# A change to a kernel

A Trainium2 kernel in raw Bass. Each change is traced through the code before it is run; then its result is given, and at the end why.

## The inputs

From the reference program:

~~~python
kernel_name = 'mk_seq_preln_d2_jaxref_r8_19a43b'
~~~

The reference program's inputs, by name, type and shape:

~~~text
L0_attn_x: float32 [1, 2048, 128]
L0_attn_Wq: float32 [128, 128]
L0_attn_Wk: float32 [128, 128]
L0_attn_Wv: float32 [128, 128]
L0_attn_Wproj: float32 [128, 128]
L0_attn_alpha_raw: float32 [16]
L0_attn_beta_raw: float32 [16]
L0_ffn_gate_w: float32 [8, 128]
L0_ffn_w1: float32 [8, 128, 256]
L0_ffn_w2: float32 [8, 256, 128]
L0_ffn_w3: float32 [8, 128, 256]
L1_attn_Wq: float32 [128, 1024]
L1_attn_bq: float32 [1024]
L1_attn_Wk: float32 [128, 64]
L1_attn_bk: float32 [64]
L1_attn_Wv: float32 [128, 64]
L1_attn_bv: float32 [64]
L1_attn_Wo: float32 [1024, 128]
L1_attn_bo: float32 [128]
L1_ffn_W1: float32 [128, 512]
L1_ffn_b1: float32 [512]
L1_ffn_W2: float32 [512, 128]
L1_ffn_b2: float32 [128]
~~~

## The kernel

This version passes the check below. Parts that the changes do not touch are left out, as marked.

~~~python
from contextlib import ExitStack
import concourse.bass as bass
from concourse import mybir
ALU = mybir.AluOpType
ACT = mybir.ActivationFunctionType
AX = mybir.AxisListType
F32 = mybir.dt.float32
F16 = mybir.dt.float16
P = 128
T = 2048
NT = T // P
NB = 4
BT = T // NB
TPB = NT // NB
HEADS = 16
DH = P // HEADS
SUB = NT
NSUB = T // SUB
RG = 4
NRG = NSUB // RG
SLOTS = 4
EXPERTS, HID, TOPK = 8, 256, 2
DK = 64
FF = 512
KT = T // P
QPIECE = 8
STEPS = KT // 2
MSPLIT = 64.0
EPS = 1e-5
MAX_CHUNKS = [2, 2, 3, 3, 3, 3, 0, 0]
FREE = {"y_ready": 2, "act1_ready": 2, "hid_ready": 2, "down_added": 3, "p_ready": 2, "pv_done": 4,
          "pool_acc": 7, "keysum_ready": 1, "mx_free": 2, "o_saved": 1, "wo_ready": 1, "wo_added": 1,
          "ff_ready": 4, "fo_added": 2, "m_psum": 16}
class Steps:
    def __init__(self, engine, sem):
        self.engine, self.sem, self.count = engine, sem, 0
    def __call__(self, instruction):
        instruction.then_inc(self.sem, 1)
        self.count = self.count + 1
        self.engine.wait_ge(self.sem, self.count)
def build(nc, io, out):
    with ExitStack() as ctx:
        def sb(name, shape, dt=F32, scope=ctx):
            return scope.enter_context(nc.sbuf_tensor(name, shape, dt))
        def sem(name):
            return ctx.enter_context(nc.semaphore(name))
        x = sb("x", [P, NT, P])
        xn = sb("xn", [P, NT, P])
        xnT = sb("xnT", [P, T])
# ... lines 50 to 54 left out
        ident = sb("ident", [P, P])
# ... lines 56 to 58 left out
        negmask = sb("negmask", [P, RG, P])
        eye4 = sb("eye4", [P, RG, P])
        ones = sb("ones", [P, 1])
        zeros16 = sb("zeros16", [DK, BT], F16)
        minus_half = sb("minus_half", [P, NT])
        earlier = sb("earlier", [P, EXPERTS, EXPERTS])
        wqkv = sb("wqkv", [P, 3 * P])
# ... lines 66 to 68 left out
        wq = sb("wq", [P, HEADS * DK])
        bq = sb("bq", [DK, HEADS])
# ... lines 71 to 90 left out
        sub = sa_("sub", [P, SLOTS, RG, 3 * P])
# ... lines 92 to 97 left out
        kprod = [kv[:, :, :],
                 sub[:, :, :, :].rearrange("p b g c -> p (b g c)")[:, 0:NT * 2 * P].rearrange("p (i c) -> p i c", i=NT)]
# ... lines 100 to 113 left out
        khh = sb("khh", [P, T], F16)
        klm = sb("klm", [DK + 2, T], F16)
        vt = sb("vt", [P, KT, DK])
        qhl = sb("qhl", [P, HEADS, BT], F16)
        qhm = sb("qhm", [DK + 2, HEADS, BT], F16)
        pr = sb("pr", [P, 4, 2, BT])
        acc = sb("acc", [P, 2, BT])
# ... lines 121 to 127 left out
        ps = ctx.enter_context(nc.psum_tensor("ps", [P, 8, BT], F32))
        def bank(b):
            return ps[:, b, :]
        MX, OB, SM = 4, 6, 7
        small16 = ps[:, SM, :].bitcast(F16)
        scratch = nc.dram_tensor("scratch", [T, 3 * P], F32, kind="Internal").ap()
        (x_in, w_in, consts, pool_step, dve_step, xn_ready, xnT_psum, xnT_ready, var_ready, rstd_ready,
         ab_exp, qkv_psum, qkv_ready, kss_ready, krn_ready, kn_ready, solved, scratch_out, qk_ready, qdots_ready,
         qprod_ready, qprod_used, kprod_ready, kk_summed, sub_zeroed, qo_psum, qo_sbuf, a_psum, a_masked, a_ready, m_psum, m_ready, y_psum, y_ready, proj_psum, x_added,
         gate_psum, shift_ready, gate_exp, up_psum, gt_psum, act1_ready, hid_ready, down_psum, down_added,
         kp_psum, kh_ready, kl_ready, vp_psum, v_ready, bo_added, q_psum, qh_ready, ql_ready, qm_copied,
         st_ready, p_ready, pv_done, pool_acc, keysum_ready, mx_ready, mx_free,
         max_step, rowmax_ready, tr_ready, t2_ready, o_saved, den_ready, den_read, wo_ready, wo_added,
         b2_added, ff_psum, ff_ready, fo_psum, fo_added, y_out, klm_ones) = (sem(n) for n in """
            x_in w_in consts pool_step dve_step xn_ready xnT_psum xnT_ready var_ready rstd_ready ab_exp
            qkv_psum qkv_ready kss_ready krn_ready kn_ready solved scratch_out qk_ready qdots_ready qprod_ready qprod_used kprod_ready kk_summed sub_zeroed qo_psum qo_sbuf a_psum
            a_masked a_ready m_psum m_ready y_psum y_ready proj_psum x_added gate_psum shift_ready gate_exp
            up_psum gt_psum act1_ready hid_ready down_psum down_added kp_psum kh_ready kl_ready vp_psum v_ready
            bo_added q_psum qh_ready ql_ready qm_copied st_ready p_ready pv_done pool_acc
            keysum_ready mx_ready mx_free max_step rowmax_ready tr_ready t2_ready o_saved den_ready den_read
            wo_ready wo_added b2_added ff_psum ff_ready fo_psum fo_added y_out klm_ones""".split())
        sub_in = [sem(f"sub_in{b}") for b in range(SLOTS)]
# ... lines 150 to 165 left out
        UP = 2 * NB
        NCH = TPB * NB
        ADDS = STEPS - 1
        def pieces(i):
            n = 1 + sum(-(-j // QPIECE) for j in range(1, i))
            return [(n + k, s, min(s + QPIECE, i)) for k, s in enumerate(range(0, i, QPIECE))]
        @block.sync
        def _(sp):
            sp.dma_start(x[:, :, :], xv).then_inc(x_in, 16)
            scr = scratch.rearrange("(p i) c -> p i c", p=P)
            for b in range(NB):
                rows = slice(TPB * b, TPB * (b + 1))
                sp.wait_ge(solved, TPB * (b + 1))
                sp.dma_start(scr[:, rows, :], ukk[:, rows, :, :].rearrange("p i a c -> p i (a c)")
                             ).then_inc(scratch_out, 16)
            sp.wait_ge(scratch_out, 16 * NB)
            sp.wait_ge(sub_zeroed, 1)
            groups = scratch.rearrange("(q g i) c -> q i g c", g=RG, i=SUB)
            with sp.Fori(0, NRG // SLOTS) as it:
# ... lines 185 to 190 left out
            def load_expert(e, s):
                loaded = ew_in[s]
                sp.dma_start(ew1[:, s, :], io["ew1"][bass.ds(e, 1)].rearrange("o d h -> (o d) h")).then_inc(loaded, 16)
                sp.dma_start(ew3[:, s, :], io["ew3"][bass.ds(e, 1)].rearrange("o d h -> (o d) h")).then_inc(loaded, 16)
                sp.dma_start(ew2[:, s, :, :],
                             io["ew2"][bass.ds(e, 1)].rearrange("o (j p) c -> (o p) j c", p=P)).then_inc(loaded, 16)
# ... lines 197 to 207 left out
        def _(pool):
            pool.sem_inc(pool_acc, FREE["pool_acc"])
# ... lines 210 to 223 left out
            for g in range(RG):
                nc.gpsimd.tensor_scalar(negmask[:, g, :], mask[:, :], -1.0, None, ALU.mult)
            nc.gpsimd.memset(ones[:, :], 1.0)
            nc.gpsimd.memset(zeros16[:, :], 0.0)
            nc.gpsimd.memset(yT[:, 0, :], 0.0)
            nc.gpsimd.memset(minus_half[:, :], -0.5)
            step(nc.gpsimd.memset(earlier[:, :, :], 1.0))
# ... lines 231 to 233 left out
            def rsqrt_rows(k):
                pool.wait_ge(var_ready, k)
                nc.gpsimd.tensor_tensor(rstd[:, :], var[:, :], minus_half[:, :],
                                        ALU.pow).then_inc(rstd_ready, 1)
            pool.wait_ge(consts, 1)
            rsqrt_rows(1)
            def query_keys(i):
                if i > 2:
                    pool.wait_ge(qdots_ready, i - 2)
                nc.gpsimd.tensor_tensor(qk[i % 2][:, 0:i, :], kaq[:, i, 1, :].unsqueeze(1).broadcast_to([P, i, P]),
                                        ukk[:, 0:i, 2, :], ALU.mult).then_inc(qk_ready, 1)
            def weigh_updates(i):
                pool.wait_ge(qdots_ready, i)
                pool.wait_ge(solved, i)
                for n, s0, s1 in pieces(i):
                    if n > 2:
                        pool.wait_ge(qprod_used, n - 2)
                    for a in range(2):
                        last = nc.gpsimd.tensor_tensor(
                            qprod[:, n % 2, 0:s1 - s0, a, :].rearrange("p s (h d) -> p s h d", d=DH),
                            ukk[:, s0:s1, a, :].rearrange("p s (h d) -> p s h d", d=DH),
                            qdots[:, i % 2, s0 * HEADS:s1 * HEADS].rearrange("p (s h) -> p s h", h=HEADS).unsqueeze(3)
                            .broadcast_to([P, s1 - s0, HEADS, DH]), ALU.mult)
                    last.then_inc(qprod_ready, 1)
            pool.wait_ge(kn_ready, 1)
            query_keys(1)
            for i in range(1, SUB):
                if i < SUB - 1:
                    query_keys(i + 1)
                weigh_updates(i)
            pool.wait_ge(solved, SUB)
            nc.gpsimd.memset(sub[:, :, :, :], 0.0).then_inc(sub_zeroed, 1)
            with pool.Fori(0, NRG // SLOTS) as it:
                for b in range(SLOTS):
                    pool.wait_ge(a_masked, (it * SLOTS + b) * 2 + 2)
                    nc.gpsimd.tensor_tensor(amat[:, b, :, :], amat[:, b, :, :], eye4[:, :, :],
                                            ALU.add).then_inc(a_ready, 1)
            rsqrt_rows(2)
            rsqrt_rows(3)
            pool.wait_ge(rstd_ready, 3)
            nc.gpsimd.memset(klm[DK:DK + 2, :], 1.0).then_inc(klm_ones, 1)
            pool.wait_ge(klm_ones, 1)
            nc.gpsimd.memset(klm[DK:DK + 1, :], MSPLIT).then_inc(klm_ones, 1)
            pool.wait_ge(klm_ones, 2)
            pool.wait_ge(xn_ready, 3 * NB)
            nc.gpsimd.tensor_tensor(x[:, :, :], x[:, :, :], bo[:, :].unsqueeze(1).broadcast_to([P, NT, P]),
                                    ALU.add).then_inc(bo_added, 1)
            with pool.Fori(0, NB) as qb:
                for h in range(HEADS):
                    pool.wait_ge(qh_ready, qb * HEADS + h + 1)
                    nc.gpsimd.tensor_tensor(qhm[0:DK, h, :], qhl[0:DK, h, :], zeros16[:, :],
                                            ALU.add).then_inc(qm_copied, 1)
                with pool.Fori(0, HEADS) as h:
                    u = qb * HEADS + h
                    for j in range(1, ADDS + 1):
                        pool.wait_ge(p_ready, u * STEPS + j + 1 + FREE["p_ready"])
                        if j == 1:
                            pool.wait_ge(keysum_ready, u + FREE["keysum_ready"])
                            first = pr[:, 0, :, :]
                        else:
                            pool.wait_ge(pool_acc, u * ADDS + j - 1 + FREE["pool_acc"])
                            first = acc[:, :, :]
                        nc.gpsimd.tensor_tensor(acc[:, :, :], first, pr[:, j % 4, :, :],
                                                ALU.add).then_inc(pool_acc, 1)
            rsqrt_rows(4)
            pool.wait_ge(xn_ready, 4 * NB)
            nc.gpsimd.tensor_tensor(x[:, :, :], x[:, :, :], b2[:, :].unsqueeze(1).broadcast_to([P, NT, P]),
                                    ALU.add).then_inc(b2_added, 1)
        @block.scalar
        def _(act):
            act.sem_inc(act1_ready, FREE["act1_ready"])
            act.sem_inc(p_ready, FREE["p_ready"])
# ... lines 306 to 311 left out
            def copy_xnT(k, b):
                act.wait_ge(xnT_psum, NB * (k - 1) + b + 1)
                nc.scalar.activation(xnT[:, BT * b:BT * (b + 1)], bank(b), ACT.Copy).then_inc(xnT_ready, 1)
# ... lines 315 to 322 left out
            for i in range(SUB):
                act.wait_ge(qo_psum, i + 1)
                if i > 0:
                    act.wait_ge(qprod_used, pieces(i)[-1][0])
                    nc.scalar.activation(yT[:, i, :], ps[:, 2 * (i % 2), 0:P], ACT.Copy)
                nc.scalar.activation(qT[:, i, :], ps[:, 2 * (i % 2) + 1, 0:P], ACT.Copy).then_inc(qo_sbuf, 1)
            for b in range(NB):
                copy_xnT(2, b)
            act.wait_ge(shift_ready, 1)
            nc.scalar.activation(probs[:, :, :], probs[:, :, :], ACT.Exp).then_inc(gate_exp, 1)
            with act.Fori(0, EXPERTS) as e:
                for n in range(UP):
                    act.wait_ge(up_psum, e * UP + n + 1)
                    act.wait_ge(hid_ready, e * UP + n - 1 + FREE["hid_ready"])
                    nc.scalar.activation(act1[:, n % 2, :], bank(2 * (n % 2)), ACT.Silu).then_inc(act1_ready, 1)
            for b in range(NB):
                copy_xnT(3, b)
            for b in range(NB):
                act.wait_ge(kp_psum, b + 1)
                nc.scalar.activation(khh[:, BT * b:BT * (b + 1)], bank(b), ACT.Identity,
                                     bias=bk2[:, 0:1]).then_inc(kh_ready, 1)
            def save_output(u):
                act.wait_ge(pv_done, (u + 1) * STEPS + FREE["pv_done"])
                act.wait_ge(wo_ready, u + FREE["wo_ready"])
                nc.scalar.activation(osb[:, :], bank(OB), ACT.Copy).then_inc(o_saved, 1)
            def exps(u, prev, nxt):
                for j in range(STEPS):
                    act.wait_ge(st_ready, u * STEPS + j + 1)
                    act.wait_ge(pv_done, u * STEPS + j - 3 + FREE["pv_done"])
                    if j < 4:
                        act.wait_ge(pool_acc, u * ADDS - 3 + j + FREE["pool_acc"])
                    else:
                        act.wait_ge(pool_acc, u * ADDS + max(1, j - 4) + FREE["pool_acc"])
                    nc.scalar.activation(pr[:, j % 4, :, :], ps[:, 2 * (j % 2):2 * (j % 2) + 2, :],
                                         ACT.Exp).then_inc(p_ready, 1)
                    if j == 0 and prev:
                        save_output(u - 1)
                if not nxt:
                    save_output(u)
            with act.Fori(0, NB) as qb:
                for k in range(HEADS // 2):
                    act.wait_ge(q_psum, qb * (HEADS // 2) + k + 1)
                    for half in range(2):
                        rows = slice(DK * half, DK * (half + 1))
                        h = 2 * k + half
                        nc.scalar.activation(qhl[0:DK, h, :], ps[rows, k % 4, :], ACT.Identity,
                                             bias=bq[:, h:h + 1]).then_inc(qh_ready, 1)
                exps(qb * HEADS, False, True)
                with act.Fori(1, HEADS - 1) as h:
                    exps(qb * HEADS + h, True, True)
                exps(qb * HEADS + HEADS - 1, True, False)
            for b in range(NB):
                copy_xnT(4, b)
            with act.Fori(0, NB // 2) as it:
                for s in range(2):
                    for j in range(FF // P):
                        act.wait_ge(ff_psum, (it * 2 + s) * (FF // P) + j + 1)
                        nc.scalar.activation(ffT[:, s, j, :], bank(j), ACT.Relu,
                                             bias=b1[:, j:j + 1]).then_inc(ff_ready, 1)
        @block.vector
        def _(dve):
            V = nc.vector
# ... lines 385 to 388 left out
            dve.sem_inc(mx_free, FREE["mx_free"])
# ... lines 390 to 392 left out
            def layernorm(k):
                step(V.tensor_reduce(row_sum[:, :], x[:, :, :], AX.X, ALU.add))
                step(V.tensor_scalar(mean[:, :], row_sum[:, :], 1.0 / P, None, ALU.mult))
                step(V.tensor_tensor(xn[:, :, :], x[:, :, :], mean[:, :].unsqueeze(2).broadcast_to([P, NT, P]),
                                     ALU.subtract))
                step(V.tensor_tensor(work[:, :, :], xn[:, :, :], xn[:, :, :], ALU.mult))
                step(V.tensor_reduce(row_sum[:, :], work[:, :, :], AX.X, ALU.add))
                V.tensor_scalar(var[:, :], row_sum[:, :], 1.0 / P, EPS, ALU.mult, ALU.add).then_inc(var_ready, 1)
                dve.wait_ge(rstd_ready, k)
                for b in range(NB):
                    t = slice(TPB * b, TPB * (b + 1))
                    V.tensor_tensor(xn[:, t, :], xn[:, t, :], rstd[:, t].unsqueeze(2).broadcast_to([P, TPB, P]),
                                    ALU.mult).then_inc(xn_ready, 1)
# ... lines 406 to 433 left out
            step(V.tensor_tensor(heads(kaq[:, :, 0, :]), heads(kn), per_head(ab[:, 0, :]), ALU.mult))
            V.tensor_copy(ukk[:, :, 1, :], kaq[:, :, 0, :]).then_inc(solved, 1)
            dve.wait_ge(solved, 1)
            def key_dots(i):
                row = kaq[:, i, 0, :].unsqueeze(1).broadcast_to([P, i, P])
                step(V.tensor_tensor(prod1[:, 0:i, :], row, ukk[:, 0:i, 2, :], ALU.mult))
                step(V.tensor_reduce(dots[:, 0:i * HEADS], prod1[:, 0:i, :].rearrange("p s (h d) -> p (s h) d", d=DH),
                                     AX.X, ALU.add))
            def products(i, s0, s1):
                for a in range(2):
                    last = V.tensor_tensor(heads(kprod[i % 2][:, s0:s1, a * P:(a + 1) * P]),
                                           heads(ukk[:, s0:s1, a, :]),
                                           dots[:, s0 * HEADS:s1 * HEADS].rearrange("p (s h) -> p s h", h=HEADS)
                                           .unsqueeze(3).broadcast_to([P, s1 - s0, HEADS, DH]), ALU.mult)
                last.then_inc(kprod_ready, 1)
            key_dots(1)
            for i in range(1, SUB):
# ... lines 451 to 454 left out
                V.tensor_reduce(qdots[:, i % 2, 0:i * HEADS],
                                qk[i % 2][:, 0:i, :].rearrange("p s (h d) -> p (s h) d", d=DH), AX.X,
                                ALU.add).then_inc(qdots_ready, 1)
                if i < SUB - 1:
                    dve.wait_ge(kprod_ready, 2 * i - 1)
                    key_dots(i + 1)
                    products(i + 1, 0, i)
                dve.wait_ge(kk_summed, i)
                own = ukk[:, i, 0:2, :].rearrange("p a c -> p (a c)")
                V.tensor_tensor(own, own, ps[:, 4 + i % 2, 0:2 * P], ALU.subtract).then_inc(solved, 1)
                dve.wait_ge(solved, i + 1)
            V.memset(mst[:, 0, :], 0.0).then_inc(m_ready, 1)
            def mask_transitions(c, b, half):
                dve.wait_ge(a_psum, c + 1)
                two = slice(2 * half, 2 * half + 2)
                V.tensor_tensor(amat[:, b, two, :], ps[:, b % 2, :].rearrange("p (g c) -> p g c", g=RG)[:, two, :],
                                negmask[:, 0:2, :], ALU.mult).then_inc(a_masked, 1)
            def add_outputs(c, b):
                dve.wait_ge(y_psum, c + 1)
                cols = yT[:, :, bass.ds(c * RG, RG)].rearrange("p i g -> p g i")
                V.tensor_tensor(cols, ps[:, 4 + b % 2, 0:RG * SUB].rearrange("p (g i) -> p g i", g=RG), cols,
                                ALU.add).then_inc(y_ready, 1)
            def states(c, b, first, last):
                for g in range(RG):
                    dve.wait_ge(m_psum, c * RG + g + 1 + FREE["m_psum"])
                    V.tensor_tensor(mst[:, (g + 1) % RG, :], ps[:, 2 + b % 2, g * P:(g + 1) * P], mask[:, :],
                                    ALU.mult).then_inc(m_ready, 1)
                    if g == 0 and not first:
                        add_outputs(c - 1, (b - 1) % SLOTS)
                    if g >= 2 and not last:
                        mask_transitions(c + 2, (b + 2) % SLOTS, g - 2)
# ... lines 486 to 523 left out
            def add_expert(e, b):
                n = e * NB + b
                dve.wait_ge(down_psum, n + 1)
                dve.wait_ge(down_added, n + FREE["down_added"])
                for t in range(TPB):
                    i = TPB * b + t
                    last = V.scalar_tensor_tensor(x[:, i, :], ps[:, 4 + b % 2, t * P:(t + 1) * P],
                                                  gatew[:, i, bass.ds(e, 1)], x[:, i, :], ALU.mult, ALU.add)
                last.then_inc(down_added, 1)
# ... lines 533 to 552 left out
            def chunk_max(u, m):
                dve.wait_ge(mx_ready, u * NCH + m + 1)
                V.tensor_reduce(cmax[:, m // NB, m % NB:m % NB + 1], bank(MX + m % 2), AX.X,
                                ALU.max).then_inc(mx_free, 1)
            def split_max(u):
                dve.wait_ge(mx_free, (u + 1) * NCH + FREE["mx_free"])
                V.tensor_reduce(nmax[:, :], cmax[:, :, :], AX.X, ALU.max, negate=True).then_inc(max_step, 1)
                dve.wait_ge(max_step, u * 2 + 1)
                V.tensor_scalar(m16[:, :, 0], nmax[:, :], 1.0 / MSPLIT, None, ALU.mult).then_inc(max_step, 1)
                dve.wait_ge(max_step, u * 2 + 2)
                V.scalar_tensor_tensor(m16[:, :, 1], m16[:, :, 0], -MSPLIT, nmax[:, :], ALU.mult,
                                       ALU.add).then_inc(rowmax_ready, 1)
            def place_max(u, h):
                dve.wait_ge(tr_ready, u + 1)
                V.tensor_copy(qhm[DK:DK + 2, bass.ds(h, 1), :].rearrange("p o c -> p (o c)"),
                              small16[DK:DK + 2, 0:BT]).then_inc(t2_ready, 1)
            def finish_sum(u):
                dve.wait_ge(pool_acc, (u + 1) * ADDS + FREE["pool_acc"])
                V.tensor_tensor(keysum[:, :], acc[:, 0, :], acc[:, 1, :], ALU.add).then_inc(keysum_ready, 1)
            def read_denominator(u):
                dve.wait_ge(den_ready, u + 1)
                V.reciprocal(rden[:, :], ps[:, SM, 0:TPB]).then_inc(den_read, 1)
            def add_head(u, qb):
                dve.wait_ge(wo_ready, u + 1 + FREE["wo_ready"])
                dve.wait_ge(wo_added, u + FREE["wo_added"])
                dve.wait_ge(den_read, u + 1)
                for t in range(TPB):
                    row = x[:, bass.ds(qb * TPB + t, 1), :].rearrange("p o c -> p (o c)")
                    last = V.scalar_tensor_tensor(row, ps[:, SM, t * P:(t + 1) * P], rden[:, t:t + 1], row, ALU.mult,
                                                  ALU.add)
                last.then_inc(wo_added, 1)
            def head(u, qb, h, prev, nxt):
                m = 0
                for j in range(STEPS):
                    if nxt:
                        for _ in range(MAX_CHUNKS[j]):
                            chunk_max(u + 1, m)
                            m += 1
                    if j == 1 and prev:
                        finish_sum(u - 1)
                    if j == 3 and prev:
                        read_denominator(u - 1)
                    if j == 4 and prev:
                        add_head(u - 1, qb)
                    if j == 6 and nxt:
                        split_max(u + 1)
                    if j == 7 and nxt:
                        place_max(u + 1, h + 1)
                if not nxt:
                    finish_sum(u)
                    read_denominator(u)
                    add_head(u, qb)
            dve.wait_ge(bo_added, 1)
            with dve.Fori(0, NB) as qb:
                for k in range(HEADS // 2):
                    dve.wait_ge(qh_ready, qb * HEADS + 2 * k + 2)
                    for half in range(2):
                        rows = slice(DK * half, DK * (half + 1))
                        h = 2 * k + half
                        V.scalar_tensor_tensor(qhl[DK:2 * DK, h, :], ps[rows, k % 4, :], bq[:, h:h + 1],
                                               qhl[0:DK, h, :], ALU.add, ALU.subtract).then_inc(ql_ready, 1)
                u0 = qb * HEADS
                for m in range(NCH):
                    chunk_max(u0, m)
                split_max(u0)
                place_max(u0, 0)
                head(u0, qb, 0, False, True)
                with dve.Fori(1, HEADS - 1) as h:
                    head(u0 + h, qb, h, True, True)
                head(u0 + HEADS - 1, qb, HEADS - 1, True, False)
            dve.wait_ge(wo_added, NB * HEADS + FREE["wo_added"])
            layernorm(4)
            dve.wait_ge(b2_added, 1)
            with dve.Fori(0, NB // 2) as it:
                for s in range(2):
                    dve.wait_ge(fo_psum, it * 2 + s + 1)
                    t = bass.ds((it * 2 + s) * TPB, TPB)
                    V.tensor_tensor(x[:, t, :], ps[:, 4 + s, :].rearrange("p (t c) -> p t c", t=TPB), x[:, t, :],
                                    ALU.add).then_inc(fo_added, 1)
        @block.tensor
        def _(pe):
            mm = nc.tensor.matmul
            pe.sem_inc(m_psum, FREE["m_psum"])
            pe.sem_inc(pv_done, FREE["pv_done"])
            pe.sem_inc(wo_ready, FREE["wo_ready"])
            def transpose_xn(k, b):
                pe.wait_ge(xn_ready, NB * (k - 1) + b + 1)
                for t in range(TPB):
                    last = nc.tensor.transpose(ps[:, b, t * P:(t + 1) * P], xn[:, TPB * b + t, :], ident[:, :])
                last.then_inc(xnT_psum, 1)
            def tile(i):
                return xnT[:, i * P:(i + 1) * P]
# ... lines 645 to 648 left out
            for b in range(NB):
                pe.wait_ge(xnT_ready, b + 1)
                for i in range(TPB * b, TPB * (b + 1)):
                    if i >= 4:
                        pe.wait_ge(qkv_ready, i - 3)
                    mm(ps[:, 4 + i % 4, 0:3 * P], tile(i), wqkv[:, :], start=True, stop=True).then_inc(qkv_psum, 1)
            def sum_products(i):
                if i > 2:
                    pe.wait_ge(solved, i - 1)
                for s in range(i):
                    if s == 0 and i > 1:
                        pe.wait_ge(kprod_ready, 2 * i - 2)
                    if s == i - 1:
                        pe.wait_ge(kprod_ready, 2 * i - 1)
                    last = mm(ps[:, 4 + i % 2, 0:2 * P], ident[:, :], kprod[i % 2][:, s, :], start=(s == 0),
                              stop=(s == i - 1))
                last.then_inc(kk_summed, 1)
            def sum_updates(i):
                o_bank, q_bank = ps[:, 2 * (i % 2), 0:P], ps[:, 2 * (i % 2) + 1, 0:P]
                if i < 2:
                    pe.wait_ge(xnT_ready, NB)
                else:
                    pe.wait_ge(qo_sbuf, i - 1)
                mm(q_bank, kaq[:, i, 1, :], ident[:, :], start=True, stop=(i == 0)).then_inc(qo_psum, 1)
                for n, s0, s1 in pieces(i):
                    pe.wait_ge(qprod_ready, n)
                    for s in range(s0, s1):
                        mm(o_bank, qprod[:, n % 2, s - s0, 0, :], ident[:, :], start=(s == 0), stop=(s == i - 1))
                        last = mm(q_bank, qprod[:, n % 2, s - s0, 1, :], neg_ident[:, :], start=False,
                                  stop=(s == i - 1))
                    last.then_inc(qprod_used, 1)
# ... lines 680 to 685 left out
            def operand(b, g, k):
                return sub[:, b, g, k * P:(k + 1) * P]
            def transitions(c, b, gs):
                for g in gs:
                    last = mm(ps[:, b % 2, g * P:(g + 1) * P], operand(b, g, 1), operand(b, g, 2), start=True,
                              stop=True)
                if gs[-1] == RG - 1:
                    last.then_inc(a_psum, 1)
            def additions(b, gs):
                for g in gs:
                    mm(ps[:, 2 + b % 2, g * P:(g + 1) * P], operand(b, g, 2), operand(b, g, 0), start=(g == 0),
                       stop=False, skip_group_check=True)
# ... lines 698 to 735 left out
            def expert_down(e, b, s):
                n = e * NB + b
                pe.wait_ge(hid_ready, n * 2 + 2 + FREE["hid_ready"])
                pe.wait_ge(down_added, n - 1 + FREE["down_added"])
                for t in range(TPB):
                    for j in range(HID // P):
                        last = mm(ps[:, 4 + b % 2, t * P:(t + 1) * P], hidT[:, b % 2, j, t * P:(t + 1) * P],
                                  ew2[:, s, j, :], start=(j == 0), stop=(j == HID // P - 1))
                last.then_inc(down_psum, 1)
# ... lines 745 to 761 left out
            for b in range(NB):
                pe.wait_ge(xnT_ready, 2 * NB + b + 1)
                mm(bank(b), wk2[:, :, :].rearrange("p a d -> p (a d)"), xnT[:, BT * b:BT * (b + 1)], start=True,
                   stop=True).then_inc(kp_psum, 1)
            for n in range(2):
                for t in range(8):
                    last = mm(ps[:, 4 + n, t * DK:(t + 1) * DK], tile(8 * n + t), wv[:, :], start=True, stop=True)
                last.then_inc(vp_psum, 1)
            pe.wait_ge(kl_ready, NB)
            pe.wait_ge(v_ready, 2)
            pe.wait_ge(klm_ones, 2)
            def scores(u, h, j, a):
                keys = slice((2 * j + a) * P, (2 * j + a + 1) * P)
                dst = bank(2 * (j % 2) + a)
                pe.wait_ge(p_ready, u * STEPS + j - 1 + FREE["p_ready"])
                mm(dst, khh[:, keys], qhl[:, bass.ds(h, 1), :].rearrange("p o c -> p (o c)"), start=True, stop=False)
                last = mm(dst, klm[:, keys], qhm[:, bass.ds(h, 1), :].rearrange("p o c -> p (o c)"), start=False,
                          stop=True)
                if a == 1:
                    last.then_inc(st_ready, 1)
            def max_scores(u, h, m):
                pe.wait_ge(mx_free, u * NCH + m - 1 + FREE["mx_free"])
                qt, kb = m // NB, m % NB
                mm(bank(MX + m % 2), qhl[:, bass.ds(h, 1), qt * P:(qt + 1) * P].rearrange("p o c -> p (o c)"),
                   khh[:, kb * BT:(kb + 1) * BT], start=True, stop=True).then_inc(mx_ready, 1)
            def turn_max(u):
                pe.wait_ge(rowmax_ready, u + 1)
                pe.wait_ge(wo_added, u - 1 + FREE["wo_added"])
                for qt in range(TPB):
                    last = nc.tensor.transpose(small16[DK:DK + 2, qt * P:(qt + 1) * P], m16[:, qt, :], ident16[:, :])
                last.then_inc(tr_ready, 1)
            def weigh_values(u, j):
                pe.wait_ge(p_ready, u * STEPS + j + 1 + FREE["p_ready"])
                if j == 0:
                    pe.wait_ge(o_saved, u + FREE["o_saved"])
                for a in range(2):
                    last = mm(ps[DK * a:DK * (a + 1), OB, :], vt[:, 2 * j + a, :], pr[:, j % 4, a, :], start=(j == 0),
                              stop=(j == STEPS - 1))
                last.then_inc(pv_done, 1)
            def denominator(u):
                pe.wait_ge(keysum_ready, u + 1 + FREE["keysum_ready"])
                for t in range(TPB):
                    last = mm(ps[:, SM, t:t + 1], keysum[:, t * P:(t + 1) * P], ones[:, :], start=True, stop=True)
                last.then_inc(den_ready, 1)
            def project_head(u, h):
                pe.wait_ge(den_read, u + 1)
                pe.wait_ge(o_saved, u + 1 + FREE["o_saved"])
                for t in range(TPB):
                    last = mm(ps[:, SM, t * P:(t + 1) * P], osb[:, t * P:(t + 1) * P],
                              wo2[:, bass.ds(h, 1), :].rearrange("p o c -> p (o c)"), start=True, stop=True)
                last.then_inc(wo_ready, 1)
            def head(u, h, prev, nxt):
                m = 0
                for j in range(STEPS):
                    if j == 0:
                        pe.wait_ge(t2_ready, u + 1)
                    chunks = list(range(m, m + MAX_CHUNKS[j])) if nxt else []
                    m += len(chunks)
                    scores(u, h, j, 0)
                    if chunks:
                        max_scores(u + 1, h + 1, chunks[0])
                    scores(u, h, j, 1)
                    if j == 7 and nxt:
                        turn_max(u + 1)
                    if chunks:
                        max_scores(u + 1, h + 1, chunks[1])
                    if j > 0:
                        weigh_values(u, j - 1)
                    elif prev:
                        weigh_values(u - 1, STEPS - 1)
                    if len(chunks) > 2:
                        max_scores(u + 1, h + 1, chunks[2])
                    if j == 2 and prev:
                        denominator(u - 1)
                    if j == 4 and prev:
                        project_head(u - 1, h - 1)
                if not nxt:
                    weigh_values(u, STEPS - 1)
                    denominator(u)
                    project_head(u, h)
            with pe.Fori(0, NB) as qb:
                u0 = qb * HEADS
                for k in range(HEADS // 2):
                    if k < 4:
                        pe.wait_ge(p_ready, u0 * STEPS + FREE["p_ready"])
                    else:
                        pe.wait_ge(ql_ready, qb * HEADS + 2 * (k - 3))
                    mm(bank(k % 4), wq[:, k * P:(k + 1) * P], xnT[:, bass.ds(qb * BT, BT)], start=True,
                       stop=True).then_inc(q_psum, 1)
                pe.wait_ge(ql_ready, qb * HEADS + HEADS)
                pe.wait_ge(qm_copied, qb * HEADS + HEADS)
                for m in range(NCH):
                    max_scores(u0, 0, m)
                turn_max(u0)
                head(u0, 0, False, True)
                with pe.Fori(1, HEADS - 1) as h:
                    head(u0 + h, h, True, True)
                head(u0 + HEADS - 1, HEADS - 1, True, False)
            for b in range(NB):
                transpose_xn(4, b)
            NF = FF // P
# ... lines 863 to 877 left out
def kernel(**inputs):
# ... lines 879 to 896 left out
    io = {name: nc.dram_tensor("in_" + name, a.shape, mybir.dt.from_np(a.dtype), kind="ExternalInput").ap()
          for name, a in arrays.items()}
    shape = arrays["x"].shape
    out = nc.dram_tensor("out", shape, F32, kind="ExternalOutput").ap()
# ... lines 901 to 904 left out
~~~

## The check

Each version is built for the chip and then run in the instruction-level simulator with its race detector on. The run must end, and the outputs must be finite and agree with the reference within bounds. A version can fail by a data race, a semaphore race, a deadlock, NaN or inf, wrong values, a read of memory that it has not written, or a refusal by the build. The simulator fills memory that was never written with NaN and refuses most reads of bytes that still belong to an earlier tile.

## Change 1, to the kernel above

~~~diff
--- before.py
+++ after.py
@@ -27,7 +27,7 @@
 STEPS = KT // 2
 MSPLIT = 64.0
 EPS = 1e-5
-MAX_CHUNKS = [2, 2, 3, 3, 3, 3, 0, 0]
+MAX_CHUNKS = [3, 2, 3, 3, 3, 2, 0, 0]
 FREE = {"y_ready": 2, "act1_ready": 2, "hid_ready": 2, "down_added": 3, "p_ready": 2, "pv_done": 4,
           "pool_acc": 7, "keysum_ready": 1, "mx_free": 2, "o_saved": 1, "wo_ready": 1, "wo_added": 1,
           "ff_ready": 4, "fo_added": 2, "m_psum": 16}
@@ -59,7 +59,6 @@
         negmask = sb("negmask", [P, RG, P])
         eye4 = sb("eye4", [P, RG, P])
         ones = sb("ones", [P, 1])
-        zeros16 = sb("zeros16", [DK, BT], F16)
         minus_half = sb("minus_half", [P, NT])
         earlier = sb("earlier", [P, EXPERTS, EXPERTS])
         wqkv = sb("wqkv", [P, 3 * P])
@@ -114,6 +113,8 @@
         khh = sb("khh", [P, T], F16)
         klm = sb("klm", [DK + 2, T], F16)
         vt = sb("vt", [P, KT, DK])
+        wqp = sb("wqp", [P, 2 * DK])
+        bqp = sb("bqp", [DK, 2])
         qhl = sb("qhl", [P, HEADS, BT], F16)
         qhm = sb("qhm", [DK + 2, HEADS, BT], F16)
         pr = sb("pr", [P, 4, 2, BT])
@@ -135,7 +136,7 @@
          ab_exp, qkv_psum, qkv_ready, kss_ready, krn_ready, kn_ready, solved, scratch_out, qk_ready, qdots_ready,
          qprod_ready, qprod_used, kprod_ready, kk_summed, sub_zeroed, qo_psum, qo_sbuf, a_psum, a_masked, a_ready, m_psum, m_ready, y_psum, y_ready, proj_psum, x_added,
          gate_psum, shift_ready, gate_exp, up_psum, gt_psum, act1_ready, hid_ready, down_psum, down_added,
-         kp_psum, kh_ready, kl_ready, vp_psum, v_ready, bo_added, q_psum, qh_ready, ql_ready, qm_copied,
+         kp_psum, kh_ready, kl_ready, vp_psum, v_ready, bo_added, wq_ready, q_psum, qh_ready, ql_ready, qm_copied,
          st_ready, p_ready, pv_done, pool_acc, keysum_ready, mx_ready, mx_free,
          max_step, rowmax_ready, tr_ready, t2_ready, o_saved, den_ready, den_read, wo_ready, wo_added,
          b2_added, ff_psum, ff_ready, fo_psum, fo_added, y_out, klm_ones) = (sem(n) for n in """
@@ -143,7 +144,7 @@
             qkv_psum qkv_ready kss_ready krn_ready kn_ready solved scratch_out qk_ready qdots_ready qprod_ready qprod_used kprod_ready kk_summed sub_zeroed qo_psum qo_sbuf a_psum
             a_masked a_ready m_psum m_ready y_psum y_ready proj_psum x_added gate_psum shift_ready gate_exp
             up_psum gt_psum act1_ready hid_ready down_psum down_added kp_psum kh_ready kl_ready vp_psum v_ready
-            bo_added q_psum qh_ready ql_ready qm_copied st_ready p_ready pv_done pool_acc
+            bo_added wq_ready q_psum qh_ready ql_ready qm_copied st_ready p_ready pv_done pool_acc
             keysum_ready mx_ready mx_free max_step rowmax_ready tr_ready t2_ready o_saved den_ready den_read
             wo_ready wo_added b2_added ff_psum ff_ready fo_psum fo_added y_out klm_ones""".split())
         sub_in = [sem(f"sub_in{b}") for b in range(SLOTS)]
@@ -166,6 +167,18 @@
         UP = 2 * NB
         NCH = TPB * NB
         ADDS = STEPS - 1
+        def attention(engine, pair):
+            last_k = HEADS // 2 - 1
+            def rest(qb):
+                with engine.Fori(1, last_k) as k:
+                    pair(qb, k, qb, k + 1, False, False)
+            pair(0, 0, 0, 1, True, False)
+            with engine.Fori(0, NB - 1) as qb:
+                rest(qb)
+                pair(qb, last_k, qb + 1, 0, False, False)
+                pair(qb + 1, 0, qb + 1, 1, False, False)
+            rest(NB - 1)
+            pair(NB - 1, last_k, None, None, False, True)
         def pieces(i):
             n = 1 + sum(-(-j // QPIECE) for j in range(1, i))
             return [(n + k, s, min(s + QPIECE, i)) for k, s in enumerate(range(0, i, QPIECE))]
@@ -224,7 +237,6 @@
             for g in range(RG):
                 nc.gpsimd.tensor_scalar(negmask[:, g, :], mask[:, :], -1.0, None, ALU.mult)
             nc.gpsimd.memset(ones[:, :], 1.0)
-            nc.gpsimd.memset(zeros16[:, :], 0.0)
             nc.gpsimd.memset(yT[:, 0, :], 0.0)
             nc.gpsimd.memset(minus_half[:, :], -0.5)
             step(nc.gpsimd.memset(earlier[:, :, :], 1.0))
@@ -261,8 +273,6 @@
                 if i < SUB - 1:
                     query_keys(i + 1)
                 weigh_updates(i)
-            pool.wait_ge(solved, SUB)
-            nc.gpsimd.memset(sub[:, :, :, :], 0.0).then_inc(sub_zeroed, 1)
             with pool.Fori(0, NRG // SLOTS) as it:
                 for b in range(SLOTS):
                     pool.wait_ge(a_masked, (it * SLOTS + b) * 2 + 2)
@@ -279,10 +289,6 @@
             nc.gpsimd.tensor_tensor(x[:, :, :], x[:, :, :], bo[:, :].unsqueeze(1).broadcast_to([P, NT, P]),
                                     ALU.add).then_inc(bo_added, 1)
             with pool.Fori(0, NB) as qb:
-                for h in range(HEADS):
-                    pool.wait_ge(qh_ready, qb * HEADS + h + 1)
-                    nc.gpsimd.tensor_tensor(qhm[0:DK, h, :], qhl[0:DK, h, :], zeros16[:, :],
-                                            ALU.add).then_inc(qm_copied, 1)
                 with pool.Fori(0, HEADS) as h:
                     u = qb * HEADS + h
                     for j in range(1, ADDS + 1):
@@ -345,7 +351,18 @@
                 act.wait_ge(pv_done, (u + 1) * STEPS + FREE["pv_done"])
                 act.wait_ge(wo_ready, u + FREE["wo_ready"])
                 nc.scalar.activation(osb[:, :], bank(OB), ACT.Copy).then_inc(o_saved, 1)
-            def exps(u, prev, nxt):
+            def save_queries(n, k):
+                act.wait_ge(q_psum, n + 1)
+                for half in range(2):
+                    head = qhl[0:DK, bass.ds(2 * k + half, 1), :].rearrange("p o c -> p (o c)")
+                    nc.scalar.activation(head, ps[DK * half:DK * (half + 1), MX, :], ACT.Identity,
+                                         bias=bqp[:, half:half + 1]).then_inc(qh_ready, 1)
+            def copy_queries(n, k, half):
+                act.wait_ge(qh_ready, 2 * n + half + 1)
+                src = qhl[0:DK, bass.ds(2 * k + half, 1), :].rearrange("p o c -> p (o c)")
+                dst = qhm[0:DK, bass.ds(2 * k + half, 1), :].rearrange("p o c -> p (o c)")
+                nc.scalar.activation(dst, src, ACT.Copy).then_inc(qm_copied, 1)
+            def exps(u, prev, n, next_k):
                 for j in range(STEPS):
                     act.wait_ge(st_ready, u * STEPS + j + 1)
                     act.wait_ge(pv_done, u * STEPS + j - 3 + FREE["pv_done"])
@@ -357,20 +374,20 @@
                                          ACT.Exp).then_inc(p_ready, 1)
                     if j == 0 and prev:
                         save_output(u - 1)
-                if not nxt:
-                    save_output(u)
-            with act.Fori(0, NB) as qb:
-                for k in range(HEADS // 2):
-                    act.wait_ge(q_psum, qb * (HEADS // 2) + k + 1)
-                    for half in range(2):
-                        rows = slice(DK * half, DK * (half + 1))
-                        h = 2 * k + half
-                        nc.scalar.activation(qhl[0:DK, h, :], ps[rows, k % 4, :], ACT.Identity,
-                                             bias=bq[:, h:h + 1]).then_inc(qh_ready, 1)
-                exps(qb * HEADS, False, True)
-                with act.Fori(1, HEADS - 1) as h:
-                    exps(qb * HEADS + h, True, True)
-                exps(qb * HEADS + HEADS - 1, True, False)
+                    if next_k is not None:
+                        if j == 5:
+                            save_queries(n + 1, next_k)
+                        if j >= 6:
+                            copy_queries(n + 1, next_k, j - 6)
+            def pair(qb, k, next_qb, next_k, first, last):
+                n = qb * (HEADS // 2) + k
+                exps(2 * n, not first, n, next_k)
+                exps(2 * n + 1, True, n, None)
+            save_queries(0, 0)
+            copy_queries(0, 0, 0)
+            copy_queries(0, 0, 1)
+            attention(act, pair)
+            save_output(NB * HEADS - 1)
             for b in range(NB):
                 copy_xnT(4, b)
             with act.Fori(0, NB // 2) as it:
@@ -441,7 +458,7 @@
                                      AX.X, ALU.add))
             def products(i, s0, s1):
                 for a in range(2):
-                    last = V.tensor_tensor(heads(kprod[i % 2][:, s0:s1, a * P:(a + 1) * P]),
+                    last = V.tensor_tensor(heads(kprod[1 - i % 2][:, s0:s1, a * P:(a + 1) * P]),
                                            heads(ukk[:, s0:s1, a, :]),
                                            dots[:, s0 * HEADS:s1 * HEADS].rearrange("p (s h) -> p s h", h=HEADS)
                                            .unsqueeze(3).broadcast_to([P, s1 - s0, HEADS, DH]), ALU.mult)
@@ -459,6 +476,9 @@
                     dve.wait_ge(kprod_ready, 2 * i - 1)
                     key_dots(i + 1)
                     products(i + 1, 0, i)
+                if i == SUB - 1:
+                    dve.wait_ge(kk_summed, i - 1)
+                    V.memset(sub[:, :, :, :], 0.0).then_inc(sub_zeroed, 1)
                 dve.wait_ge(kk_summed, i)
                 own = ukk[:, i, 0:2, :].rearrange("p a c -> p (a c)")
                 V.tensor_tensor(own, own, ps[:, 4 + i % 2, 0:2 * P], ALU.subtract).then_inc(solved, 1)
@@ -581,45 +601,54 @@
                     last = V.scalar_tensor_tensor(row, ps[:, SM, t * P:(t + 1) * P], rden[:, t:t + 1], row, ALU.mult,
                                                   ALU.add)
                 last.then_inc(wo_added, 1)
-            def head(u, qb, h, prev, nxt):
+            def pick_weights(k):
+                V.tensor_copy(bqp[:, :], bq[:, bass.ds(2 * k, 2)])
+                V.tensor_copy(wqp[:, :], wq[:, bass.ds(2 * k * DK, 2 * DK)]).then_inc(wq_ready, 1)
+            def low_queries(n, k):
+                dve.wait_ge(qh_ready, 2 * n + 2)
+                for half in range(2):
+                    dst = qhl[DK:2 * DK, bass.ds(2 * k + half, 1), :].rearrange("p o c -> p (o c)")
+                    high = qhl[0:DK, bass.ds(2 * k + half, 1), :].rearrange("p o c -> p (o c)")
+                    V.scalar_tensor_tensor(dst, ps[DK * half:DK * (half + 1), MX, :], bqp[:, half:half + 1], high,
+                                           ALU.add, ALU.subtract).then_inc(ql_ready, 1)
+            def head(u, n, prev, next_head, next_k):
                 m = 0
                 for j in range(STEPS):
-                    if nxt:
+                    if next_head is not None:
                         for _ in range(MAX_CHUNKS[j]):
                             chunk_max(u + 1, m)
                             m += 1
-                    if j == 1 and prev:
+                    if j == 0 and next_k is not None:
+                        dve.wait_ge(ql_ready, 2 * n + 2)
+                        pick_weights(next_k)
+                    if j == 1 and prev is not None:
                         finish_sum(u - 1)
-                    if j == 3 and prev:
+                    if j == 3 and prev is not None:
                         read_denominator(u - 1)
-                    if j == 4 and prev:
-                        add_head(u - 1, qb)
-                    if j == 6 and nxt:
+                    if j == 4 and prev is not None:
+                        add_head(u - 1, prev)
+                    if j == 6 and next_head is not None:
                         split_max(u + 1)
-                    if j == 7 and nxt:
-                        place_max(u + 1, h + 1)
-                if not nxt:
-                    finish_sum(u)
-                    read_denominator(u)
-                    add_head(u, qb)
+                    if j == 6 and next_k is not None:
+                        low_queries(n + 1, next_k)
+                    if j == 7 and next_head is not None:
+                        place_max(u + 1, next_head)
+            def pair(qb, k, next_qb, next_k, first, last):
+                n = qb * (HEADS // 2) + k
+                before = None if first else (qb - 1 if isinstance(k, int) and k == 0 else qb)
+                head(2 * n, n, before, 2 * k + 1, next_k)
+                head(2 * n + 1, n, qb, None if last else 2 * next_k, None)
             dve.wait_ge(bo_added, 1)
-            with dve.Fori(0, NB) as qb:
-                for k in range(HEADS // 2):
-                    dve.wait_ge(qh_ready, qb * HEADS + 2 * k + 2)
-                    for half in range(2):
-                        rows = slice(DK * half, DK * (half + 1))
-                        h = 2 * k + half
-                        V.scalar_tensor_tensor(qhl[DK:2 * DK, h, :], ps[rows, k % 4, :], bq[:, h:h + 1],
-                                               qhl[0:DK, h, :], ALU.add, ALU.subtract).then_inc(ql_ready, 1)
-                u0 = qb * HEADS
-                for m in range(NCH):
-                    chunk_max(u0, m)
-                split_max(u0)
-                place_max(u0, 0)
-                head(u0, qb, 0, False, True)
-                with dve.Fori(1, HEADS - 1) as h:
-                    head(u0 + h, qb, h, True, True)
-                head(u0 + HEADS - 1, qb, HEADS - 1, True, False)
+            pick_weights(0)
+            low_queries(0, 0)
+            for m in range(NCH):
+                chunk_max(0, m)
+            split_max(0)
+            place_max(0, 0)
+            attention(dve, pair)
+            finish_sum(NB * HEADS - 1)
+            read_denominator(NB * HEADS - 1)
+            add_head(NB * HEADS - 1, NB - 1)
             dve.wait_ge(wo_added, NB * HEADS + FREE["wo_added"])
             layernorm(4)
             dve.wait_ge(b2_added, 1)
@@ -660,7 +689,7 @@
                         pe.wait_ge(kprod_ready, 2 * i - 2)
                     if s == i - 1:
                         pe.wait_ge(kprod_ready, 2 * i - 1)
-                    last = mm(ps[:, 4 + i % 2, 0:2 * P], ident[:, :], kprod[i % 2][:, s, :], start=(s == 0),
+                    last = mm(ps[:, 4 + i % 2, 0:2 * P], ident[:, :], kprod[1 - i % 2][:, s, :], start=(s == 0),
                               stop=(s == i - 1))
                 last.then_inc(kk_summed, 1)
             def sum_updates(i):
@@ -779,7 +808,9 @@
                           stop=True)
                 if a == 1:
                     last.then_inc(st_ready, 1)
-            def max_scores(u, h, m):
+            def max_scores(u, h, m, pairs_ready):
+                if m == 0:
+                    pe.wait_ge(ql_ready, pairs_ready)
                 pe.wait_ge(mx_free, u * NCH + m - 1 + FREE["mx_free"])
                 qt, kb = m // NB, m % NB
                 mm(bank(MX + m % 2), qhl[:, bass.ds(h, 1), qt * P:(qt + 1) * P].rearrange("p o c -> p (o c)"),
@@ -810,53 +841,54 @@
                     last = mm(ps[:, SM, t * P:(t + 1) * P], osb[:, t * P:(t + 1) * P],
                               wo2[:, bass.ds(h, 1), :].rearrange("p o c -> p (o c)"), start=True, stop=True)
                 last.then_inc(wo_ready, 1)
-            def head(u, h, prev, nxt):
+            def make_queries(n, qb):
+                pe.wait_ge(wq_ready, n + 1)
+                pe.wait_ge(mx_free, 2 * n * NCH - 1 + FREE["mx_free"])
+                mm(bank(MX), wqp[:, :], xnT[:, bass.ds(qb * BT, BT)], start=True, stop=True).then_inc(q_psum, 1)
+            def head(u, h, prev, next_head, ready, n, next_qb):
                 m = 0
+                nxt = next_head is not None
                 for j in range(STEPS):
                     if j == 0:
                         pe.wait_ge(t2_ready, u + 1)
+                        pe.wait_ge(qm_copied, u + 1)
                     chunks = list(range(m, m + MAX_CHUNKS[j])) if nxt else []
                     m += len(chunks)
                     scores(u, h, j, 0)
                     if chunks:
-                        max_scores(u + 1, h + 1, chunks[0])
+                        max_scores(u + 1, next_head, chunks[0], ready)
                     scores(u, h, j, 1)
                     if j == 7 and nxt:
                         turn_max(u + 1)
                     if chunks:
-                        max_scores(u + 1, h + 1, chunks[1])
+                        max_scores(u + 1, next_head, chunks[1], ready)
                     if j > 0:
                         weigh_values(u, j - 1)
-                    elif prev:
+                    elif prev is not None:
                         weigh_values(u - 1, STEPS - 1)
                     if len(chunks) > 2:
-                        max_scores(u + 1, h + 1, chunks[2])
-                    if j == 2 and prev:
+                        max_scores(u + 1, next_head, chunks[2], ready)
+                    if j == 2 and prev is not None:
                         denominator(u - 1)
-                    if j == 4 and prev:
-                        project_head(u - 1, h - 1)
-                if not nxt:
-                    weigh_values(u, STEPS - 1)
-                    denominator(u)
-                    project_head(u, h)
-            with pe.Fori(0, NB) as qb:
-                u0 = qb * HEADS
-                for k in range(HEADS // 2):
-                    if k < 4:
-                        pe.wait_ge(p_ready, u0 * STEPS + FREE["p_ready"])
-                    else:
-                        pe.wait_ge(ql_ready, qb * HEADS + 2 * (k - 3))
-                    mm(bank(k % 4), wq[:, k * P:(k + 1) * P], xnT[:, bass.ds(qb * BT, BT)], start=True,
-                       stop=True).then_inc(q_psum, 1)
-                pe.wait_ge(ql_ready, qb * HEADS + HEADS)
-                pe.wait_ge(qm_copied, qb * HEADS + HEADS)
-                for m in range(NCH):
-                    max_scores(u0, 0, m)
-                turn_max(u0)
-                head(u0, 0, False, True)
-                with pe.Fori(1, HEADS - 1) as h:
-                    head(u0 + h, h, True, True)
-                head(u0 + HEADS - 1, HEADS - 1, True, False)
+                    if j == 4 and prev is not None:
+                        project_head(u - 1, prev)
+                    if j == 5 and next_qb is not None:
+                        make_queries(n + 1, next_qb)
+            def pair(qb, k, next_qb, next_k, first, last):
+                n = qb * (HEADS // 2) + k
+                before = None if first else (HEADS - 1 if isinstance(k, int) and k == 0 else 2 * k - 1)
+                head(2 * n, 2 * k, before, 2 * k + 1, 2 * n + 2, n, next_qb)
+                head(2 * n + 1, 2 * k + 1, 2 * k, None if last else 2 * next_k, 2 * n + 4, n, None)
+            pe.wait_ge(wq_ready, 1)
+            pe.wait_ge(v_ready, 2)
+            mm(bank(MX), wqp[:, :], xnT[:, 0:BT], start=True, stop=True).then_inc(q_psum, 1)
+            for m in range(NCH):
+                max_scores(0, 0, m, 2)
+            turn_max(0)
+            attention(pe, pair)
+            weigh_values(NB * HEADS - 1, STEPS - 1)
+            denominator(NB * HEADS - 1)
+            project_head(NB * HEADS - 1, HEADS - 1)
             for b in range(NB):
                 transpose_xn(4, b)
             NF = FF // P
~~~

### Trace

**Step 1, the hunks.**
- `MAX_CHUNKS` becomes [3,2,3,3,3,2,0,0].
- `zeros16`, its memset and the Pool copies into `qhm` go. `wqp` [128,128] F32, `bqp` [64,2] F32 and semaphore `wq_ready` are new.
- `attention` is a shared loop over pairs of heads.
- The zeroing of `sub` moves from Pool to DVE at i = 15, and `kprod` parity flips in DVE and PE.
- ACT gets `save_queries` (bank MX=4 to `qhl`), `copy_queries` (`qhl` to `qhm`) and a new `exps`.
- DVE gets `pick_weights`, `low_queries` and a new `head`.
- PE gets `make_queries` into bank 4, a `ql_ready` wait in `max_scores`, a `qm_copied` wait in `head`, and drains only at the end.

**Step 2, counts and space.** 3+2+3+3+3+2 = 16 = `NCH`. Chunk indices are 0-2, 3-4, 5-7, 8-10, 11-13, 14-15. `chunks[1]` exists wherever chunks do. Per partition, SBUF gains 520 B and loses 1024 B. No printed line still names `zeros16`.

**Step 3, parity flip.** Odd i now uses `kv`, even i uses `sub`. Does the DVE memset destroy products still to be read? At i=15 the products for 15 lie in `kprod[0]`, `kv`. The last user of `sub` is i=14. `dve.wait_ge(kk_summed, i - 1)` asks 14, which comes after `sum_products(14)`, which itself waited `kprod_ready` 27. Both the writes and the reads of `sub` are therefore finished. The wait was already met in trip 14, so it cannot block.
`sub_zeroed` still receives one increment and SP waits for 1.

**Step 4, first use of `kv`.** Is the raw k/v data still needed? `key_dots` reads `kaq` and `ukk`, Pool reads `kaq`, `ukk` and `qdots`, and DVE waits `solved` 1 first. The readers of `kv` in lines 406 to 433 are left out, so a small doubt stays. Slot reuse is symmetric: the write for i+1 follows `kk_summed` i-1.
Pool also loses `wait_ge(solved, SUB)`; its next work waits `a_masked`, produced by DVE well after solved 16.

**Step 5, the pair walk.** `attention` issues pair (0,0). For qb=0,1,2 it issues k=1..6, then (qb,7) and (qb+1,0). Last come k=1..6 of qb=3 and (3,7). That is 1+3·8+6+1 = 32 pairs, n = 0..31 in order. In the loop k=6 names next_k=7; (qb,7) names (qb+1,0); (3,7) names None. `2 * next_k` is not evaluated when `last` holds.
Previous heads: PE gives 15 at literal k=0, else 2k-1. DVE gives row block qb-1 at k=0, so for u=16 `add_head(15, 0)` gets the right block. Both agree with u-1.

**Step 6, weights.** Who writes `wqp` and `bqp` before reading? `pick_weights(0)` copies `bqp`, then `wqp` with `wq_ready` 1, and PE waits 1. ACT reads `bqp` after `q_psum` 1, downstream of the later copy on strict-FIFO DVE. DVE's own read follows `qh_ready` 2, through the same chain, so it is not the stale same-engine read the Trainium skill's VectorE page warns of.
Does DVE know `wq` is loaded? The `w_in` waits are left out; DVE already reads `bq`, and a long chain through PE precedes.
Rewrite in head 2n: `dve.wait_ge(ql_ready, 2 * n + 2)` means both low halves of pair n are complete. Those waited for `qh_ready`, which waited for `q_psum`. The PE read of `wqp`, ACT's bias reads and DVE's scalar reads are all over.
The later scopes reuse memory of earlier phases, but the first write follows `bo_added`, after the expert phase and layernorm 3.

**Step 7, bank 4.** First trip: the direct matmul follows `v_ready` 2, so the v projections in banks 4 and 5 have been read. Middle trip, n=8: `make_queries(9)` waits `mx_free` ≥ 2·9·16-1+2 = 289. With 2 free, that is 287 chunk reads, so chunk 14 of head 17 has left bank 4. Chunk 15 may still be read, but in bank 5.
ACT then reads bank 4 on `q_psum` 10. DVE's `low_queries(9)` waits `qh_ready` 20, so the two readers never coincide; the Trainium skill's PSUM page makes even two readers a collision.
The next writer is `max_scores(18, ..., 0, 20)` in head 17, which waits `ql_ready` 20 = 2·9+2. Head 16's chunks wait 18, already met. Last trip: `make_queries(31)` is issued from n=30, and pair 31 issues none.

**Step 8, `qhl` and `qhm`.** `copy_queries` waits `qh_ready` 2n+half+1, the semaphore of the very write it reads. `qm_copied` gets two per pair; head u waits u+1, and 2n+2 copies exist before head 2n can finish waiting. `place_max` writes partitions 64 and 65, ACT writes 0 to 63. The old contents of a slot were used seven or eight pairs earlier, and st_ready waits order those PE reads. Low-half operands keep one PSUM tensor input, and both SBUF inputs start at partition 0. F16 to F16 Copy keeps the value.

**Step 9, deadlock in head u=2n.** DVE's third chunk at j=0 needs PE's chunk 2, behind `weigh_values(u-1, 7)`, which needs exp 7 of u-1. That exp waits `pool_acc` for add 3 of u-1, free of this DVE point. DVE then picks weights and takes chunks 3 and 4. `finish_sum(u-1)` lets Pool start head u. Exp 4 needs Pool's first add; PE has chunks 3 and 4 out at j=1, so this resolves.
At j=2 PE issues the denominator. At j=3 DVE reads it after chunk 10, already issued. At j=4 PE issues chunk 13 before `project_head`, then DVE runs `add_head`.
At j=5 PE issues chunks 14 and 15 and `weigh_values` 4, then waits for chunk 14. DVE reads that without needing the queries. ACT, after exp 5, waits `q_psum`; PE needed only exp 4 to get there. DVE at j=6 does `split_max` before `low_queries`, so `turn_max` at PE j=7 has `rowmax_ready`. `place_max` follows `tr_ready`. No cycle appears.

**Step 10, boundaries and end.** At u=0, `prev` is None in PE and DVE and False in ACT. `turn_max(0)` waits `wo_added` 0. Crossing u=15 to 16 uses the same formulas as any other head. After u=63 PE does the last weighing, denominator and projection; ACT saves output 63; DVE finishes sum 63 and adds to block 3. `wo_added` reaches 65 as layernorm 4 asks. Pool's loop of adds is unchanged and sees the same counts. `xnT` is overwritten only after layernorm 4.

**Step 11, weighing.** No fault is found. The riskiest new access is the query product sharing bank 4 with the chunk maxima. It is closed by `pe.wait_ge(mx_free, 2 * n * NCH - 1 + FREE["mx_free"])` before it and `pe.wait_ge(ql_ready, pairs_ready)` after it. The left-out readers of `kv` and register use under nested loops remain as doubts. The forecast is a pass.

Verdict before the run: it passes the check (chance of passing: 84 in 100).

### Result

The version passed the check.

## Why change 1 passed

A near version failed with a data race:

~~~text
PsumBankConflict: PSUM bank conflict (core 0): PE WRITE(ps) and the earlier DVE READ(ps) both use PSUM bank 4, partitions 0-31, and nothing orders them: the earlier instruction is DVE instruction #646 and engine PE is only synchronized with DVE instructions through #645.
Prior Instruction I-2474 : DVE TensorReduce wait:S[mx_ready]>=31 out=[dt.float32@cmax_set+14:[[16, 128], [1, 1]]] in=[dt.float32@ps_set+2048:[[4096, 128], [1, 512]]] op=AluOpType.max axis=AxisListType.X  update:S[mx_free]++1
[cut]
~~~

From that version to this one:

~~~diff
--- before.py
+++ after.py
@@ -844,10 +844,9 @@
             def make_queries(n, qb):
                 pe.wait_ge(wq_ready, n + 1)
-                pe.wait_ge(mx_free, (2 * n - 1) * NCH - 1 + FREE["mx_free"])
+                pe.wait_ge(mx_free, 2 * n * NCH - 1 + FREE["mx_free"])
                 mm(bank(MX), wqp[:, :], xnT[:, bass.ds(qb * BT, BT)], start=True, stop=True).then_inc(q_psum, 1)
-            def head(u, h, prev, next_head, n, next_qb):
+            def head(u, h, prev, next_head, ready, n, next_qb):
                 m = 0
                 nxt = next_head is not None
-                ready = 2 * n + 2 if next_qb is not None or not nxt else 2 * n + 4
                 for j in range(STEPS):
                     if j == 0:
@@ -879,6 +878,6 @@
                 n = qb * (HEADS // 2) + k
                 before = None if first else (HEADS - 1 if isinstance(k, int) and k == 0 else 2 * k - 1)
-                head(2 * n, 2 * k, before, 2 * k + 1, n, next_qb)
-                head(2 * n + 1, 2 * k + 1, 2 * k, None if last else 2 * next_k, n, None)
+                head(2 * n, 2 * k, before, 2 * k + 1, 2 * n + 2, n, next_qb)
+                head(2 * n + 1, 2 * k + 1, 2 * k, None if last else 2 * next_k, 2 * n + 4, n, None)
             pe.wait_ge(wq_ready, 1)
             pe.wait_ge(v_ready, 2)
~~~

The easiest place to break is bank 4, which the query product now shares with the chunk maxima. The order comes from the code: `pe.wait_ge(mx_free, 2 * n * NCH - 1 + FREE["mx_free"])`.

For `make_queries(1, ...)` it asks 33. Two are given free, so 31 reads are finished, the last being chunk 14 of head 1, the last even chunk before the product. Chunk 15 uses bank 5.

The near version asked `(2 * n - 1) * NCH - 1 + FREE["mx_free"]`, 17 for n = 1, or 15 reads. That covers only chunk 14 of head 0. The message names the missed read: `wait:S[mx_ready]>=31` is 16 + 14 + 1, so u = 1, m = 14, and `ps_set+2048` is bank 4. PE was synchronized through #645, likely chunk 13, because `max_scores` for chunk 15 asks 32, or 30 reads. The PE instruction is not printed; it is likely the query product.

The PSUM page says PE writing while DVE reads one bank and quadrant is a collision.

After the product, `pe.wait_ge(ql_ready, pairs_ready)` holds the next bank 4 write until both low halves are read. The near version's `ready` would also ask 66 in head 62, while only 64 increments exist; not run. The passing version asks 64.

On a chip. No chip run of this version is shown, and a pass in the simulator leaves that open.

The trace in hindsight. The forecast was right. Step 7 decided it: its 289, 287 reads and "chunk 14 of head 17" recount correctly, and it has the bank 4 order on both sides.

Step 8 has one false claim: "2n+2 copies exist before head 2n can finish waiting". For n = 0, head 0 waits `qm_copied` 1, so only one copy is assured; head 1 asks for the second. For later pairs ACT's order makes it true. It is harmless.

Step 4 rested on left-out readers of `kv`, and step 6 on left-out `w_in` waits. The simulator pass settles both doubts, and step 11's register doubt, for this check only.

To carry over. When a new matmul borrows a PSUM bank inside a rotating read pattern, compute which read its wait covers, and check that it includes the last read of that same bank issued before it.
